# A change to a kernel

A Trainium2 kernel in raw Bass. Each change is traced through the code before it is run; then its result is given, and at the end why.

## The inputs

The reference program's inputs, by name, type and shape:

~~~text
x: float32 [8, 256, 1024]
itok_B_0_2: int32 [8]
itok_B_0_23: int32 [8]
L0_cond_W: float32 [1024, 1024]
L0_cond_lora_A: float32 [5, 1024, 32]
L0_cond_lora_B_w: float32 [1024, 32]
L1_cond_W: float32 [1024, 1024]
L1_cond_b: float32 [1024]
L1_cond_lora_As: float32 [32, 1024, 16]
L1_cond_lora_Bs: float32 [32, 16, 1024]
~~~

## The kernel

This version passes the check below. Parts that the changes do not touch are left out, as marked.

~~~python
from contextlib import ExitStack
import concourse.bass as bass
from concourse import mybir
ACT = mybir.ActivationFunctionType
ALU = mybir.AluOpType
F32 = mybir.dt.float32
F32R = mybir.dt.float32r
T = 512
NK = 8
NO = 8
R = 32
NB = 6
NRAW = 3
LOAD_RATE = 245.0
WARM = 9
S0, S1 = 16.0 / 32.0, 32.0 / 16.0
PASSES = ((0, 0), (0, 1), (1, 0))
ORDER = (("A11", "B11"), ("A12", "B21"), ("S1", "T1"), ("S4", "B22"), ("S2", "T2"), ("S3", "T3"), ("A22", "T4"))
class Token:
    def __init__(self):
        self.sem = self.value = self.end = None
        self.due = 1e9
        self.made = False
class Job:
    def __init__(self, lane, waits, emit, token, took):
        self.lane, self.waits, self.emit, self.token, self.took = lane, waits, emit, token, took
        self.due = 1e9
        self.kb = 0
class Plan:
    def __init__(self):
        self.jobs = []
    def put(self, lane, waits, emit, token, took):
        for t in waits:
            assert t.made
        token.made = True
        self.jobs.append(Job(lane, list(waits), emit, token, took))
    def rehearse(self, first_matmul):
        now = first_matmul
# ... lines 39 to 51 left out
        order = {n: [] for n in lanes}
        waiting = {n: list(j) for n, j in lanes.items()}
        def ready(job):
            if any(t.end is None for t in job.waits):
                return None
            return max([0.0] + [t.end for t in job.waits])
        while at_pe < len(tensor) or any(waiting.values()):
            best = None
            for n in waiting:
                found = [(max(free[n], r), j.due, i, j) for i, j in enumerate(waiting[n]) for r in [ready(j)] if r is not None]
                if found:
                    soonest = min(f[0] for f in found)
# ... lines 64 to 84 left out
        return order, tensor
def wait_all(eng, waits, done):
    for t in waits:
        if done.get(t.sem, 0) < t.value:
            done[t.sem] = t.value
            eng.wait_ge(t.sem, t.value)
def bass_blocks(nc, x, labels, w0, a0, b0, w1, bias, a1, b1, out):
    ctx = ExitStack()
    with ctx:
        def sb(name, shape, dt, where=None):
            return (where or ctx).enter_context(nc.sbuf_tensor(name, shape, dt))
        def sem(name):
            return ctx.enter_context(nc.semaphore(name))
        wb = {n: sb("w_" + n, [128, 4, 512], F32) for n in ("A11", "A12", "A21", "B11", "B12", "B21", "B22")}
        bstk_home = ExitStack()
        wb["A22"] = sb("w_A22", [128, 4, 512], F32, bstk_home)
        bstk_home.close()
        bstk = [sb(f"bstk{n}", [128, 1024], F32R) for n in range(2)]
        mb = {n: sb("m_" + n, [128, 4, 512], F32) for n in ("11", "12", "21", "22")}
        small = ExitStack()
        a1s = [sb(f"a1{j}", [128, NK, 128], F32R, small) for j in "hl"]
        a1raw = sb("a1raw", [128, 8, NK, 16], F32, small)
        b0s = sb("b0s", [128, NK, 4, R], F32R, small)
        ct = [sb(f"ct{j}", [128, 512], F32R, small) for j in "hl"]
        b0raw = sb("b0raw", [128, NK, R], F32, small)
        small.close()
        keep = {n: sb("keep_" + n, [128, 4, 512], F32) for n in ("w", "s1", "s5")}
        ar = [[sb(f"ar{h}{j}", [128, 4, 4, 128], F32R) for j in "hl"] for h in range(2)]
        br = [sb(f"br{j}", [128, NB, 512], F32R) for j in "hl"]
        side = [sb(f"side{j}", [128, 2, 512], F32R) for j in "hl"]
        astk = sb("astk", [128, 2, NK, 128], F32R)
        ctile = sb("ctile", [128, NK, 128], F32)
        fsrc = sb("fsrc", [128, 128], F32R)
        fstk = sb("fstk", [128, 2, 128], F32R)
        dstk = sb("dstk", [128, 1024], F32R)
        temps = ExitStack()
        dtmp = [sb(f"dtmp{n}", [R, 512], F32, temps) for n in range(3)]
        temps.close()
        pstk = [[sb(f"pstk{n}{l}", [128, T], F32R) for l in range(2)] for n in range(2)]
        raw = [sb(f"raw{n}", [128, 512], F32) for n in range(NRAW)]
        ones = sb("ones", [128, 128], F32)
        eye = sb("eye", [128, 128], F32)
        eye_r = sb("eye_r", [128, 128], F32R)
        bias_t = sb("bias_t", [128, NO], F32)
        label_t = sb("label_t", [1, 16], mybir.dt.int32)
        ps = [ctx.enter_context(nc.psum_tensor(f"ps{i}", [128, 512], F32)) for i in range(8)]
        s_pe, s_act, s_dve, s_pool = sem("s_pe"), sem("s_act"), sem("s_dve"), sem("s_pool")
        s_tile = {(n, k): sem(f"s_{n}{k}") for n in wb for k in range(4)}
        s_keep = {(n, k): sem(f"s_{n}{k}") for n in keep for k in range(4)}
        s_raw = [sem(f"s_raw{n}") for n in range(NRAW)]
        s_a1, s_b0, s_lab, s_bias = sem("s_a1"), sem("s_b0"), sem("s_lab"), sem("s_bias")
        counts, tokens, label = {}, {}, {}
        plan = Plan()
        def tk(*name):
            return tokens.setdefault(name, Token())
        def alias(name, other):
            tokens[name] = tk(*other)
        def act(waits, emit, token, took):
            plan.put("act", waits, emit, token, took)
        def dve(waits, emit, token, took):
            plan.put("dve", waits, emit, token, took)
        def pool(waits, emit, token, took):
            plan.put("pool", waits, emit, token, took)
        def transfer(waits, pairs, s, token, kb, numbers=(), top=0, count=1):
            def emit(eng):
                for i in numbers:
                    if i not in label:
                        label[i] = eng.value_load(label_t[:, i:i + 1], min_val=0, max_val=top)
                for dst, src in pairs():
                    eng.dma_start(dst, src).then_inc(s, 16)
            plan.put("sp", list(waits) + ([tk("labels")] if numbers else []), emit, token, 0.45 * count)
            plan.jobs[-1].kb = kb
            counts[s] = counts.get(s, 0) + 16 * count
            token.sem, token.value = s, counts[s]
        bank_free = {}
        def pe(out_ap, lhs, rhs, start, waits=(), name=None):
            n = 1
            for s in rhs.shape[1:]:
                n *= s
            plan.put("pe", waits, (out_ap, lhs, rhs, start), tk(*name) if name else Token(), max(n / 2400 + 0.0133, 0.107))
            plan.jobs[-1].named = bool(name)
        def take(bank):
            return bank_free.pop(bank, [])
        tk("warm").made, tk("warm").end = True, 4.0
        dve([], lambda e: e.memset(fstk[:, :, :].bitcast(F32), 0.0), tk("fzero"), 0.3)
        dve([], lambda e: e.memset(ones[:, :], 1.0), tk("ones"), 0.2)
        pool([tk("ones")], lambda e: e.affine_select(
            eye[:, :], ones[:, :], [[-1, 128]], ALU.is_equal, 0.0, base=0, channel_multiplier=1), tk("eye"), 0.4)
        act([tk("eye")], lambda e: e.activation(eye_r[:, :], eye[:, :], ACT.Copy), tk("eye_r"), 0.3)
        dve([], lambda e: e.memset(astk[:, :, :, 64:128].bitcast(F32), 0.0), tk("zero"), 0.9)
        transfer([], lambda: [(label_t[:, :], labels)], s_lab, tk("labels"), 1)
        plan.jobs[-1].due = 3.0
        transfer([], lambda: [(bias_t[:, :], bias)], s_bias, tk("bias"), 4)
        where = {}
        def split(waits, spare, src, hi, lo, h, l, wide=1, scale=1.0):
            act(waits + spare, lambda e: e.activation(hi, src, ACT.Copy, scale=scale), h, 0.2 + 0.43 * wide)
            dve([h], lambda e: e.tensor_tensor(lo, src, hi.bitcast(F32), ALU.subtract), l, 0.15 + 0.54 * wide)
        def same(name, ks):
            for k in ks[1:]:
                alias(name + (k,), name + (ks[0],))
            return tk(*name, ks[0])
        def split_a(n, ks):
            stage, name = n // 7, ORDER[n % 7][0]
            part = slice(ks[0], ks[-1] + 1)
            src = where[stage, name][:, part, :].rearrange("p k (o c) -> p o k c", o=4)
            spare = [] if n < 2 else [tk("ct", 0, 0)] if n == 2 else [tk("P", n - 2, 3)]
            hi, lo = (ar[n % 2][j][:, :, part, :] for j in range(2))
            split([tk("f", stage, name, k) for k in ks], spare, src, hi, lo, same(("A", 0, n), ks), same(("A", 1, n), ks), len(ks))
        def slot(n, k):
            return (4 * n + k) % NB
        def split_b(n, ks):
            stage, name = n // 7, ORDER[n % 7][1]
            src = where[stage, name][:, ks[0]:ks[-1] + 1, :]
            used = [4 * n + k - NB for k in ks]
            spare = [tk("Bk", m // 4, m % 4) for m in used if m >= 0]
            hi, lo = (br[j][:, slot(n, ks[0]):slot(n, ks[-1]) + 1, :] for j in range(2))
            split([tk("f", stage, name, k) for k in ks], spare, src, hi, lo, same(("B", 0, n), ks), same(("B", 1, n), ks), len(ks))
        def b_tile(n, k, j):
            return br[j][:, slot(n, k), :]
        PAIRS = ((0, 1), (2, 3))
        def split_operands(n, groups=PAIRS):
            for ks in groups:
                split_b(n, ks)
                split_a(n, ks)
        def combine(stage, name, one, other, op, place, spare, groups=PAIRS):
            where[stage, name] = place
            for ks in groups:
                part = slice(ks[0], ks[-1] + 1)
                ins = [where[stage, b][:, part, :] for b in (one, other)]
                dve([tk("f", stage, b, k) for b in (one, other) for k in ks] + [t for k in ks for t in spare(k)],
                    lambda e, part=part, ins=ins: e.tensor_tensor(place[:, part, :], ins[0], ins[1], op),
                    same(("f", stage, name), ks), 0.15 + 0.54 * len(ks))
        def side_tiles(stage, name, ks, spare):
            src = where[stage, name][:, ks[0]:ks[-1] + 1, :]
            hi, lo = (side[j][:, :, :] for j in range(2))
            split([tk("f", stage, name, k) for k in ks], spare, src, hi, lo, same(("side", 0, stage), ks), same(("side", 1, stage), ks), len(ks))
        def xbank(stage, i):
            return 4 * (stage % 2) + i
        def ybank(stage, i):
            return 4 - 4 * (stage % 2) + i
        def bank_of(n, i):
            stage, p = n // 7, n % 7
            if p in (0, 4, 5, 6):
                return xbank(stage, i)
            turn = (0, 1, 0, 1) if stage == 0 else (1, 3, 1, 3) if p == 2 else (0, 1, 3, 0)
            return ybank(stage, turn[i])
        def step(n, i, k, end=None):
            p, bank = n % 7, bank_of(n, i)
            for a, b in PASSES:
                begins = k == 0 and (a, b) == (0, 0)
                waits = [tk("A", a, n, k), tk("B", b, n, k)]
                if begins:
                    waits = (take(bank) if p < 4 else [tk("kept", n - 4 if p == 4 else n - 1, i)]) + waits
                last_one = (a, b) == (1, 0)
                name = end if last_one and end else ("Bk", n, k) if last_one and i == 3 and n else None
                pe(ps[bank][:, :], ar[n % 2][a][:, i, k, :], b_tile(n, k, b), begins and p < 4, waits, name)
        def tile(n, i, keep_it=False):
            for k in range(4):
                step(n, i, k, ("P", n, i) if k == 3 else None)
            if i == 3:
                alias(("Bk", n, 3), ("P", n, 3))
            if keep_it:
                kept(n, i, tk("P", n, i))
        def store(stage, block, i, c, a, done, cols):
            transfer([done], lambda: [(out[2 * (stage - 1) + c, 4 * a + i][:, cols], keep[block][:, i, cols])], s_keep[block, i],
                     tk("stored", stage, block, i, c, a), 256)
        def kept(n, i, done, half=None):
            stage, p, bank = n // 7, n % 7, bank_of(n, i)
            cols = slice(0, 512) if half is None else slice(256 * half, 256 * half + 256)
            z = ps[bank][:, cols]
            token = tk("kept", n, i) if half is None else tk("kept", n, i, half)
            s1, s5, w = (where[b, stage][:, i, cols] for b in ("s1", "s5", "w"))
            def add(waits, dst, other, a):
                if stage == 0:
                    dve(waits, lambda e: e.tensor_tensor(dst, z, other, ALU.add), token, 0.72)
                else:
                    dve(waits + [tk("bias")], lambda e: e.scalar_tensor_tensor(
                        out=dst, in0=z, scalar=bias_t[:, 4 * a + i:4 * a + i + 1], in1=other, op0=ALU.add, op1=ALU.add), token, 0.76)
            def matrix(name):
                for s in (1, 2):
                    tokens["f", s, name, i] = token
            if p == 0:
                spare = {0: [], 1: [tk("tr", 1)], 2: [tk("stored", 1, "s1", i, 0, 1)] if stage == 2 else []}[stage]
                act([done] + spare, lambda e: e.activation(s1, z, ACT.Copy), token, 0.65)
            elif p == 1:
                add([done, tk("kept", n - 1, i)], s1, s1, 0)
                bank_free[bank] = [token]
                if stage == 0:
                    matrix("A11")
                else:
                    store(stage, "s1", i, 0, 0, token, cols)
            elif p == 2:
                spare = {0: [], 1: [tk("tr", 1)], 2: [tk("stored", 1, "s5", i, 1, 1)] if stage == 2 else []}[stage]
                act([done] + spare, lambda e: e.activation(s5, z, ACT.Copy), token, 0.65)
                bank_free[bank] = [token]
            elif p == 3:
                used = [tk("B", 1, n - 1, i), tk("f", stage, "T2", i)]
                dve([done, tk("kept", n - 1, i)] + used, lambda e: e.tensor_tensor(w, z, s5, ALU.add), token, 0.72)
                bank_free[bank] = [token]
            elif p == 4:
                add([done, tk("kept", n - 1, i)], w, w, 0)
                if stage == 0:
                    matrix("A21")
                else:
                    store(stage, "w", i, 1, 0, token, cols)
            elif p == 5:
                add([done] + ([tk("s5b", stage, i)] if stage else [tk("kept", n - 2, i)]), s5, s5, 1)
                if stage == 0:
                    matrix("A22")
                else:
                    store(stage, "s5", i, 1, 1, token, cols)
            else:
                if stage == 0:
                    act([done], lambda e: e.activation(mb["21"][:, i, :], z, ACT.Copy), token, 0.65)
                    matrix("A12")
                else:
                    act([done, tk("bias"), tk("stored", stage, "s1", i, 0, 0)], lambda e: e.activation(
                        s1, z, ACT.Identity, bias=bias_t[:, 4 + i:5 + i]), token, 0.7)
                    store(stage, "s1", i, 0, 1, token, cols)
                bank_free[bank] = [token]
# ... lines 305 to 309 left out
        def sum_s1(stage):
            place = where[stage, "A21"]
            combine(stage, "S1", "A21", "A22", ALU.add, place, lambda k: [])
        def sum_s2_s4(stage):
            if stage == 0:
                old2, old4 = (lambda k: [tk("A", 1, 0, k)]), (lambda k: [tk("A", 1, 1, k)])
            else:
                old2 = lambda k: [tk("A", 1, 4, k), tk("f", 0, "S3", k), tk("f", 0, "S4", k)]
                old4 = lambda k: [tk("A", 1, 3, k)]
            combine(stage, "S2", "S1", "A11", ALU.subtract, wb["A11"], old2)
            combine(stage, "S4", "A12", "S2", ALU.subtract, wb["A12"], old4)
        def sum_s3(stage):
            old = (lambda k: [tk("A", 1, 2, k), tk("f", 0, "S2", k)]) if stage == 0 else (lambda k: [tk("A", 1, 5, k)])
            combine(stage, "S3", "A22", "S2", ALU.subtract, wb["A21"], old)
        def sum_t1(stage, groups=PAIRS):
            old = {0: lambda k: [], 1: lambda k: [tk("tr", 1)], 2: lambda k: [tk("stored", 1, "w", k, 1, 0)]}[stage]
            combine(stage, "T1", "B12", "B11", ALU.subtract, where["w", stage], old, groups)
        def sum_t2(stage):
            old = (lambda k: [tk("side", 1, stage, k)]) if stage else (lambda k: [])
            combine(stage, "T2", "B22", "T1", ALU.subtract, where[stage, "B12"], old)
        def sum_t3(stage):
            combine(stage, "T3", "T2", "B11", ALU.subtract, where[stage, "B11"], lambda k: [tk("B", 1, 7 * stage, k)])
        def sum_t4(stage):
            combine(stage, "T4", "B21", "T2", ALU.subtract, where[stage, "B21"], lambda k: [tk("B", 1, 7 * stage + 1, k)])
        def load_w(name, k):
            a, b = int(name[1]) - 1, int(name[2]) - 1
            src = w0[4 * b + k, a] if name[0] == "A" else w1[4 * a + k, b]
            where[0, name] = wb[name]
            diag = name in ("A11", "A22", "B11", "B22")
            loaded = tk("loaded", name, k) if diag else tk("f", 0, name, k)
            transfer([], lambda: [(wb[name][:, k, :], src)], s_tile[name, k], loaded, 256)
            if diag:
                block = wb[name][:, k, 128 * k:128 * k + 128]
                dve([loaded, tk("eye")], lambda e: e.tensor_tensor(block, block, eye[:, :], ALU.add), tk("f", 0, name, k), 0.3)
# ... lines 344 to 356 left out
        def a1_part(h):
            return [a1s[j][:, 4 * h:4 * h + 4, :].rearrange("p k (s r) -> p s k r", s=8) for j in range(2)]
# ... lines 359 to 370 left out
        def down(bank, n, h, start, end, more=()):
            for k in range(4):
                for j in range(2):
                    first = k == 0 and j == 0
                    name = end if (k, j) == (3, 1) else ("Bk", n, k) if n == 0 and j == 1 else None
                    pe(ps[bank][:, :], b0s[:, 4 * h + k, :, :].rearrange("p q r -> p (q r)"), b_tile(n, k, j), first and start,
                       (take(bank) if first and start else list(more) if first else []) + [tk("b0l"), tk("B", j, n, k)], name)
        def across(bank, h, moving, marks, start, ks, end):
            rows = 4 * (h > 0)
            for k in ks:
                for a, b in PASSES:
                    first = k == 0 and (a, b) == (0, 0)
                    pe(ps[bank][:, :], a1s[a][:, rows + k, :], moving(k, b), first and start,
                       (take(bank) if first and start else []) + [tk("a1", a, h)] + marks(k, b),
                       end if k == ks[-1] and (a, b) == (1, 0) else None)
        def left_ring(n):
            return (lambda k, j: ar[n % 2][j][:, :, k, :]), (lambda k, j: [tk("A", j, n, k)])
        def rows_sum(bank, done, cols, dst, name, spare):
            act([done] + spare, lambda e: e.activation(dtmp[0][:, cols], ps[bank][R:2 * R, cols], ACT.Copy), tk("t", *name), 0.6)
            dve([tk("t", *name)], lambda e: e.tensor_tensor(dst, ps[bank][0:R, cols], dtmp[0][:, cols], ALU.add), tk("sum", *name), 0.7)
        def four_rows(src, dst, ready, name):
            for q in (0, 1, 3):
                act([ready], lambda e, q=q: e.activation(dst[q * R:(q + 1) * R, :], src, ACT.Copy, scale=S0), tk("four", q, *name), 0.65)
            dve([tk("four", 0, *name)], lambda e: e.scalar_tensor_tensor(
                out=dst[2 * R:3 * R, :], in0=src, scalar=S0, in1=dst[0:R, :].bitcast(F32), op0=ALU.mult, op1=ALU.subtract), tk("four", 2, *name), 0.7)
        def four_done(*name):
            return [tk("four", q, *name) for q in range(4)]
        def ct_split(bank, done, half):
            spare = [tk("tr", 0)] if half else []
            act([done] + spare, lambda e: e.activation(ct[0][:, :], ps[bank][:, :], ACT.Copy), tk("ct_h", half), 0.65)
            dve([tk("ct_h", half)], lambda e: e.tensor_tensor(ct[1][:, :], ps[bank][:, :], ct[0][:, :].bitcast(F32), ALU.subtract), tk("ct_l", half), 0.72)
            bank_free[bank] = [tk("ct_l", half)]
        def ct_turn(bank, half):
            for i in range(4):
                for j in range(2):
                    pe(ps[bank][:, 128 * i:128 * i + 128], ct[j][:, 128 * i:128 * i + 128], eye_r[:, :], j == 0,
                       (take(bank) if i == 0 and j == 0 else []) + [tk("ct_h", half), tk("ct_l", half), tk("eye_r")],
                       ("tr", half) if (i, j) == (3, 1) else None)
            act([tk("tr", half)], lambda e: e.activation(
                ctile[:, 4 * half:4 * half + 4, :], ps[bank][:, :].rearrange("p (k r) -> p k r", k=4), ACT.Copy), tk("ctile", half), 0.65)
            bank_free[bank] = [tk("ctile", half)]
        Y = [ybank(0, i) for i in range(4)]
# ... lines 413 to 429 left out
        bank_free[Y[1]] = [tk("sum", "f")]
# ... lines 431 to 438 left out
        bank_free[Y[3]] = [tk("sum", "d", 0)]
# ... lines 440 to 455 left out
        def side_across(ks):
            across(Y[3], 2, lambda k, j: side[j][:, k % 2, :], lambda k, j: [tk("side", j, 0, k)], False, ks, ("sx", ks[-1]))
# ... lines 458 to 468 left out
        bank_free[Y[2]] = [tk("sum", "d2")]
        dve([tk("sum", "d2")], lambda e: e.tensor_tensor(dtmp[2][:, :], dtmp[2][:, :], dtmp[1][:, :], ALU.add), tk("sum", "d", 1), 0.7)
        four_rows(dtmp[2][:, :], dstk[:, 512:1024], tk("sum", "d", 1), ("d", 1))
        tile(3, 2, True)
        ct_turn(Y[3], 1)
# ... lines 474 to 478 left out
        def load_x(stage, name):
            old = took_by[name]
            place = where[stage - 1, old]
            where[stage, name] = place
            home = [h for h in wb if wb[h] is place][0]
            b, c = int(name[1]) - 1, int(name[2]) - 1
            n = 7 * (stage - 1)
            for k in range(4):
                spare = {"B12": [tk("B", 1, n + 4, k), tk("f", stage - 1, "T3", k), tk("f", stage - 1, "T4", k)],
                         "B22": [tk("B", 1, n + 3, k), tk("f", stage - 1, "T2", k)],
                         "B11": [tk("B", 1, n + 5, k)], "B21": [tk("B", 1, n + 6, k)]}[old]
                transfer(spare, lambda k=k: [(place[:, k, :], x[2 * (stage - 1) + c, 4 * b + k])], s_tile[home, k],
                         tk("f", stage, name, k), 256)
        n_raw = [0]
        raw_free = [[]] * NRAW
        def load_raw(parts, count, name, numbers, top):
            s = n_raw[0] % NRAW
            n_raw[0] += 1
            transfer(raw_free[s], lambda: parts(raw[s]), s_raw[s], tk("raw", *name), 256, numbers, top, count)
            return s
        def load_a0(c):
            def parts(s):
                view = s[:, :].rearrange("p (b f) -> p b f", b=2)
                return [(view[:, b], a0[bass.ds(label[2 * c + b], 1)].rearrange("s p f -> (s p) f")) for b in range(2)]
            s = load_raw(parts, 2, ("a0", c), (2 * c, 2 * c + 1), 4)
            src = raw[s][:, :].rearrange("p (m r) -> p m r", r=R)
            view = astk[:, :, :, :].rearrange("p b k f -> p (b k) f")
            spare = [tk("zero")] + ([tk("la", c - 1)] if c else [])
            split([tk("raw", "a0", c)], spare, src, view[:, :, 0:R], view[:, :, R:2 * R], tk("ah", c), tk("al", c))
            raw_free[s] = [tk("al", c)]
            for b in range(2):
                src = ctile[:, :, 16 * (2 * c + b):16 * (2 * c + b) + 16]
                hi, lo = (astk[:, b, :, 64 + R * j + 16 * b:80 + R * j + 16 * b] for j in range(2))
                split([tk("ctile", 0), tk("ctile", 1)], spare, src, hi, lo, tk("ach", c, b), tk("ac", c, b), 0.25)
            spare = [tk("lf", c - 1)] if c else [tk("warm")]
            for b in range(2):
                src = fsrc[:, 16 * (2 * c + b):16 * (2 * c + b) + 16]
                dst = fstk[:, b, 64 + 16 * b:80 + 16 * b]
                pool(four_done("f") + spare, lambda e, dst=dst, src=src: e.tensor_copy(dst, src), tk("fc", c, b), 0.3)
        def load_b1(c):
            for h in range(2):
                def parts(s, h=h):
                    found = []
                    for b in range(2):
                        src = b1[bass.ds(label[8 + 2 * c + b], 1), h].rearrange("s r f -> (s r) f")
                        found += [(s[q * R + b * 16:q * R + b * 16 + 16, :], src) for q in range(4)]
                    return found
                s = load_raw(parts, 8, ("b1", c, h), (8 + 2 * c, 9 + 2 * c), 31)
                if c < 2:
                    spare = [t for k in range(4) for t in (tk("A", 1, 6, k), tk("f", 0, "S3", k), tk("f", 0, "S1", k), tk("side", 1, 0, k))]
                else:
                    spare = [tk("z", 1, "21" if c == 2 else "22", 3)]
                hi = bstk[c % 2][:, 512 * h:512 * (h + 1)]
                lo = bstk[c % 2][2 * R:3 * R, 512 * h:512 * (h + 1)]
                act([tk("raw", "b1", c, h)] + spare, lambda e, hi=hi, s=s: e.activation(hi, raw[s][:, :], ACT.Copy, scale=S1), tk("bh", c, h), 0.65)
                dve([tk("bh", c, h)], lambda e, lo=lo, s=s: e.scalar_tensor_tensor(
                    out=lo, in0=raw[s][2 * R:3 * R, :], scalar=S1, in1=lo.bitcast(F32), op0=ALU.mult, op1=ALU.subtract), tk("bl", c, h), 0.7)
                raw_free[s] = [tk("bl", c, h)]
        def low_a(c, bank, ks, moving, marks):
            for k in ks:
                for j in range(2):
                    for b in range(2):
                        first, end = (k, j, b) == (0, 0, 0), (k, j, b) == (NK - 1, 1, 1)
                        cols = slice(256 * b, 256 * b + 256)
                        ready = [tk(m, c) for m in ("ah", "al")] + [tk(m, c, s) for m in ("ach", "ac") for s in range(2)]
                        pe(ps[bank][:, cols], astk[:, b, k, :], moving(k, j)[:, cols], first,
                           (take(bank) + ready if first else []) + marks(k, j),
                           ("la", c) if end else ("lk", c, k) if (j, b) == (1, 1) else None)
        def low_rows(c, l, done, bank):
            dst, q = pstk[c % 2][l], 2 * l
            spare = [tk("z", 1, "21" if c == 2 else "22", 3)] if c >= 2 else four_done("d", 1) + [tk("sum", "d", 1)]
            g = [ps[bank][(q + n) * R:(q + n + 1) * R, :] for n in range(2)]
            act([done] + spare, lambda e: e.activation(dst[0:R, :], g[0], ACT.Copy), tk("p", 0, l, c), 0.6)
            act([done] + spare, lambda e: e.activation(dst[2 * R:3 * R, :], g[0], ACT.Copy), tk("p", 2, l, c), 0.6)
            dve([done] + spare, lambda e: e.tensor_copy(dst[3 * R:4 * R, :], g[1]), tk("p", 3, l, c), 0.6)
            dve([tk("p", 0, l, c), tk("p", 2, l, c)], lambda e: e.tensor_tensor(
                dst[R:2 * R, :], g[0], dst[0:R, :].bitcast(F32), ALU.subtract), tk("p", 1, l, c), 0.7)
        def rows_done(l, c):
            return [tk("p", q, l, c) for q in range(4)]
        def low_f(c, bank):
            for b in range(2):
                cols = slice(256 * b, 256 * b + 256)
                pe(ps[bank][:, cols], fstk[:, b, :], pstk[c % 2][0][:, cols], False,
                   [tk("fc", c, 0), tk("fc", c, 1)] + rows_done(0, c), ("lf", c) if b == 1 else None)
            low_rows(c, 1, tk("lf", c), bank)
            bank_free[bank] = rows_done(1, c)
        def low_b(stage, c, a, i, bank, start, name):
            o, chunk = 4 * a + i, 2 * (stage - 1) + c
            pe(ps[bank][:, :], dstk[:, 128 * o:128 * (o + 1)], pstk[c][0][:, :], start,
               (take(bank) if start else []) + four_done("d", a) + rows_done(0, chunk))
            pe(ps[bank][:, :], bstk[c][:, 128 * o:128 * (o + 1)], pstk[c][1][:, :], False,
               rows_done(1, chunk) + [tk("bh", chunk, a), tk("bl", chunk, a)], name)
        def x_ring(n, base):
            return (lambda k, j: b_tile(n, k - base, j)), (lambda k, j: [tk("B", j, n, k - base)])
        def x_side(stage):
            return (lambda k, j: side[j][:, k % 2, :]), (lambda k, j: [tk("side", j, stage, k)])
        def run_stage(stage):
            n, last = 7 * stage, stage == 2
            c0, c1 = 2 * (stage - 1), 2 * (stage - 1) + 1
            y = [ybank(stage, i) for i in range(4)]
            side_free = [tk("sx", 3)] if stage == 1 else [tk("lk", c0 - 1, 2), tk("lk", c0 - 1, 3)]
            side_tiles(stage, "B12", (0, 1), side_free)
            for i in range(3):
                tile(n, i, True)
            low_a(c0, y[2], range(4), *x_ring(n, 0))
            tile(n, 3, True)
            split_operands(n + 1)
            low_a(c0, y[2], range(4, 8), *x_ring(n + 1, 4))
            low_rows(c0, 0, tk("la", c0), y[2])
            tile(n + 1, 0)
            if stage == 1:
                sum_s2_s4(1)
            tile(n + 1, 1)
            low_f(c0, y[2])
            load_a0(c1)
            tile(n + 1, 2)
            for i in range(4):
                if i == 3:
                    tile(n + 1, 3)
                low_b(stage, 0, 0, i, bank_of(n + 1, i), False, ("z", stage, "11", i))
                kept(n + 1, i, tk("z", stage, "11", i))
            split_operands(n + 2)
            tile(n + 2, 0, True)
            low_a(c1, y[2], (0, 1), *x_side(stage))
            side_tiles(stage, "B12", (2, 3), [tk("lk", c1, 1)])
            sum_t2(stage)
            tile(n + 2, 1, True)
            tile(n + 2, 2, True)
            low_a(c1, y[2], (2, 3), *x_side(stage))
            tile(n + 2, 3, True)
            split_operands(n + 3)
            low_a(c1, y[2], range(4, 8), *x_ring(n + 3, 4))
            low_rows(c1, 0, tk("la", c1), y[2])
            tile(n + 3, 0)
            tile(n + 3, 1)
            low_f(c1, y[2])
            sum_t3(stage)
            if stage == 1:
                sum_s3(1)
                load_a0(c1 + 1)
            sum_t4(stage)
            tile(n + 3, 2)
            for i in range(4):
                if i == 3:
                    tile(n + 3, 3)
                low_b(stage, 1, 0, i, bank_of(n + 3, i), False, ("z", stage, "12", i))
                kept(n + 3, i, tk("z", stage, "12", i))
            split_operands(n + 4)
            tile(n + 4, 0, True)
            for i, bank in enumerate((y[1], y[3], y[2], y[0])):
                low_b(stage, 1, 1, i, bank, True, ("z", stage, "22", i))
                s5 = keep["s5"][:, i, :]
                dve([tk("z", stage, "22", i), tk("kept", n + 3, i)], lambda e, s5=s5, bank=bank: e.tensor_tensor(
                    s5, ps[bank][:, :], s5, ALU.add), tk("s5b", stage, i), 0.72)
                bank_free[bank] = [tk("s5b", stage, i)]
            if stage == 1:
                load_b1(3)
            for i in range(1, 4):
                tile(n + 4, i, True)
            split_operands(n + 5)
            if not last:
                load_x(stage + 1, "B21")
                load_x(stage + 1, "B11")
            for i in range(4):
                tile(n + 5, i, True)
            split_operands(n + 6)
            if not last:
                load_x(stage + 1, "B12")
                load_x(stage + 1, "B22")
                sum_t1(stage + 1)
            for i in range(4):
                tile(n + 6, i)
                low_b(stage, 0, 1, i, xbank(stage, i), False, ("z", stage, "21", i))
                for half in ((0, 1) if last and i == 3 else (None,)):
                    kept(n + 6, i, tk("z", stage, "21", i), half)
            if not last:
                load_b1(2)
                split_operands(n + 7)
        split_operands(4)
        for i in range(4):
            tile(4, i, True)
        split_operands(5)
        load_x(1, "B21")
        load_x(1, "B11")
        for i in range(4):
            tile(5, i, True)
        split_operands(6)
# ... lines 666 to 674 left out
        split_operands(7)
        for name in ("S1", "S2", "S3", "S4"):
            where[2, name] = {"S1": mb["12"], "S2": wb["A11"], "S3": wb["A21"], "S4": wb["A12"]}[name]
        run_stage(1)
        for name in ("S1", "S2", "S3", "S4"):
            for k in range(4):
                tokens["f", 2, name, k] = tk("f", 1, name, k)
        run_stage(2)
        order, tensor = plan.rehearse(5.0)
        for name, s in (("act", s_act), ("dve", s_dve), ("pool", s_pool)):
            for count, job in enumerate(order[name]):
                job.token.sem, job.token.value = s, count + 1
        count = 1
# ... lines 688 to 692 left out
        def run(eng, name, s):
            done = {}
            for job in order[name]:
                wait_all(eng, job.waits, done)
                job.emit(eng).then_inc(s, 1)
        with nc.Block() as block:
            @block.sync
            def _(eng):
                done = {}
                for job in order["sp"]:
                    wait_all(eng, job.waits, done)
                    job.emit(eng)
                for s in s_keep.values():
                    eng.wait_ge(s, counts[s])
            @block.scalar
            def _(eng):
                run(eng, "act", s_act)
            @block.vector
            def _(eng):
                run(eng, "dve", s_dve)
            @block.gpsimd
            def _(eng):
                run(eng, "pool", s_pool)
            @block.tensor
            def _(eng):
                done = {}
                wait_all(eng, [tk("fzero")], done)
                zeros = fstk[:, 0, :]
                for i in range(WARM):
                    ins = eng.matmul(ps[7][:, :], zeros, zeros.unsqueeze(1).to_broadcast([128, 4, 128]), start=True, stop=True)
                ins.then_inc(s_pe, 1)
                for job in tensor:
                    wait_all(eng, job.waits, done)
                    out_ap, lhs, rhs, first = job.emit
                    ins = eng.matmul(out_ap, lhs, rhs, start=first, stop=False, skip_group_check=True)
                    if job.named:
                        ins.then_inc(s_pe, 1)
def kernel(x, itok_B_0_2, itok_B_0_23, L0_cond_W, L0_cond_lora_A, L0_cond_lora_B_w,
# ... lines 731 to 734 left out
    def down(a, r):
        a = np.asarray(a)
        n = a.shape[0]
        return np.ascontiguousarray(a.reshape(n, NK, 128, r).transpose(0, 2, 1, 3)).reshape(n, 128, NK * r)
# ... lines 739 to 752 left out
    args = {n: nc.dram_tensor(f"in_{n}", a.shape, mybir.dt.from_np(a.dtype), kind="ExternalInput").ap()
            for n, a in arrays.items()}
    out = nc.dram_tensor("out_z", (4, NO, 128, T), F32, kind="ExternalOutput").ap()
# ... lines 756 to 760 left out
~~~

## The check

Each version is built for the chip and then run in the instruction-level simulator with its race detector on. The run must end, and the outputs must be finite and agree with the reference within bounds. A version can fail by a data race, a semaphore race, a deadlock, NaN or inf, wrong values, a read of memory that it has not written, or a refusal by the build. The simulator fills memory that was never written with NaN and refuses most reads of bytes that still belong to an earlier tile.

## Change 1, to the kernel above

~~~diff
--- before.py
+++ after.py
@@ -120,7 +120,9 @@
         temps = ExitStack()
         dtmp = [sb(f"dtmp{n}", [R, 512], F32, temps) for n in range(3)]
         temps.close()
-        pstk = [[sb(f"pstk{n}{l}", [128, T], F32R) for l in range(2)] for n in range(2)]
+        pstk = [[sb(f"pstk{n}{l}", [128, T // (l + 1)], F32R) for l in range(2)] for n in range(2)]
+        tail_rows = sb("tail_rows", [128, 1], F32)
+        less_tail = sb("less_tail", [128, 1], F32)
         raw = [sb(f"raw{n}", [128, 512], F32) for n in range(NRAW)]
         ones = sb("ones", [128, 128], F32)
         eye = sb("eye", [128, 128], F32)
@@ -171,7 +173,9 @@
         pool([tk("ones")], lambda e: e.affine_select(
             eye[:, :], ones[:, :], [[-1, 128]], ALU.is_equal, 0.0, base=0, channel_multiplier=1), tk("eye"), 0.4)
         act([tk("eye")], lambda e: e.activation(eye_r[:, :], eye[:, :], ACT.Copy), tk("eye_r"), 0.3)
-        dve([], lambda e: e.memset(astk[:, :, :, 64:128].bitcast(F32), 0.0), tk("zero"), 0.9)
+        dve([tk("eye")], lambda e: e.tensor_reduce(tail_rows[:, :], eye[:, :].rearrange("p (q h r) -> p h q r", q=4, h=2)[:, 1],
+                                                   mybir.AxisListType.XY, ALU.add), tk("tail_rows"), 0.2)
+        act([tk("tail_rows")], lambda e: e.activation(less_tail[:, :], tail_rows[:, :], ACT.Copy, scale=-1.0), tk("less_tail"), 0.3)
         transfer([], lambda: [(label_t[:, :], labels)], s_lab, tk("labels"), 1)
         plan.jobs[-1].due = 3.0
         transfer([], lambda: [(bias_t[:, :], bias)], s_bias, tk("bias"), 4)
@@ -503,25 +507,30 @@
             s = load_raw(parts, 2, ("a0", c), (2 * c, 2 * c + 1), 4)
             src = raw[s][:, :].rearrange("p (m r) -> p m r", r=R)
             view = astk[:, :, :, :].rearrange("p b k f -> p (b k) f")
-            spare = [tk("zero")] + ([tk("la", c - 1)] if c else [])
+            spare = [tk("la", c - 1)] if c else []
             split([tk("raw", "a0", c)], spare, src, view[:, :, 0:R], view[:, :, R:2 * R], tk("ah", c), tk("al", c))
             raw_free[s] = [tk("al", c)]
             for b in range(2):
                 src = ctile[:, :, 16 * (2 * c + b):16 * (2 * c + b) + 16]
-                hi, lo = (astk[:, b, :, 64 + R * j + 16 * b:80 + R * j + 16 * b] for j in range(2))
-                split([tk("ctile", 0), tk("ctile", 1)], spare, src, hi, lo, tk("ach", c, b), tk("ac", c, b), 0.25)
+                hi = astk[:, b, :, 64:112].rearrange("p k (n r) -> p k n r", n=3)
+                lo = astk[:, b, :, 112:128]
+                act([tk("ctile", 0), tk("ctile", 1)] + spare, lambda e, hi=hi, src=src: e.activation(
+                    hi, src.unsqueeze(2).to_broadcast([128, NK, 3, 16]), ACT.Copy), tk("ach", c, b), 0.52)
+                dve([tk("ach", c, b)], lambda e, hi=hi, lo=lo, src=src: e.tensor_tensor(
+                    lo, src, hi[:, :, 0, :].bitcast(F32), ALU.subtract), tk("ac", c, b), 0.3)
             spare = [tk("lf", c - 1)] if c else [tk("warm")]
             for b in range(2):
                 src = fsrc[:, 16 * (2 * c + b):16 * (2 * c + b) + 16]
-                dst = fstk[:, b, 64 + 16 * b:80 + 16 * b]
-                pool(four_done("f") + spare, lambda e, dst=dst, src=src: e.tensor_copy(dst, src), tk("fc", c, b), 0.3)
+                dst = fstk[:, b, 64:112].rearrange("p (n r) -> p n r", n=3)
+                pool(four_done("f") + spare, lambda e, dst=dst, src=src: e.tensor_copy(
+                    dst, src.unsqueeze(1).to_broadcast([128, 3, 16])), tk("fc", c, b), 0.3)
         def load_b1(c):
             for h in range(2):
                 def parts(s, h=h):
                     found = []
                     for b in range(2):
                         src = b1[bass.ds(label[8 + 2 * c + b], 1), h].rearrange("s r f -> (s r) f")
-                        found += [(s[q * R + b * 16:q * R + b * 16 + 16, :], src) for q in range(4)]
+                        found += [(s[64 * b + 16 * q:64 * b + 16 * q + 16, :], src) for q in range(4)]
                     return found
                 s = load_raw(parts, 8, ("b1", c, h), (8 + 2 * c, 9 + 2 * c), 31)
                 if c < 2:
@@ -529,11 +538,13 @@
                 else:
                     spare = [tk("z", 1, "21" if c == 2 else "22", 3)]
                 hi = bstk[c % 2][:, 512 * h:512 * (h + 1)]
-                lo = bstk[c % 2][2 * R:3 * R, 512 * h:512 * (h + 1)]
                 act([tk("raw", "b1", c, h)] + spare, lambda e, hi=hi, s=s: e.activation(hi, raw[s][:, :], ACT.Copy, scale=S1), tk("bh", c, h), 0.65)
-                dve([tk("bh", c, h)], lambda e, lo=lo, s=s: e.scalar_tensor_tensor(
-                    out=lo, in0=raw[s][2 * R:3 * R, :], scalar=S1, in1=lo.bitcast(F32), op0=ALU.mult, op1=ALU.subtract), tk("bl", c, h), 0.7)
-                raw_free[s] = [tk("bl", c, h)]
+                for b in range(2):
+                    rows = slice(64 * b + 32, 64 * b + 48)
+                    lo = bstk[c % 2][rows, 512 * h:512 * (h + 1)]
+                    dve([tk("bh", c, h)], lambda e, lo=lo, s=s, rows=rows: e.scalar_tensor_tensor(
+                        out=lo, in0=raw[s][rows, :], scalar=S1, in1=lo.bitcast(F32), op0=ALU.mult, op1=ALU.subtract), tk("bl", c, h, b), 0.7)
+                raw_free[s] = [tk("bl", c, h, 0), tk("bl", c, h, 1)]
         def low_a(c, bank, ks, moving, marks):
             for k in ks:
                 for j in range(2):
@@ -544,30 +555,51 @@
                         pe(ps[bank][:, cols], astk[:, b, k, :], moving(k, j)[:, cols], first,
                            (take(bank) + ready if first else []) + marks(k, j),
                            ("la", c) if end else ("lk", c, k) if (j, b) == (1, 1) else None)
-        def low_rows(c, l, done, bank):
-            dst, q = pstk[c % 2][l], 2 * l
-            spare = [tk("z", 1, "21" if c == 2 else "22", 3)] if c >= 2 else four_done("d", 1) + [tk("sum", "d", 1)]
-            g = [ps[bank][(q + n) * R:(q + n + 1) * R, :] for n in range(2)]
-            act([done] + spare, lambda e: e.activation(dst[0:R, :], g[0], ACT.Copy), tk("p", 0, l, c), 0.6)
-            act([done] + spare, lambda e: e.activation(dst[2 * R:3 * R, :], g[0], ACT.Copy), tk("p", 2, l, c), 0.6)
-            dve([done] + spare, lambda e: e.tensor_copy(dst[3 * R:4 * R, :], g[1]), tk("p", 3, l, c), 0.6)
-            dve([tk("p", 0, l, c), tk("p", 2, l, c)], lambda e: e.tensor_tensor(
-                dst[R:2 * R, :], g[0], dst[0:R, :].bitcast(F32), ALU.subtract), tk("p", 1, l, c), 0.7)
-        def rows_done(l, c):
-            return [tk("p", q, l, c) for q in range(4)]
+        def pstk_spare(c):
+            return [tk("z", 1, "21" if c == 2 else "22", 3)] if c >= 2 else four_done("d", 1) + [tk("sum", "d", 1)]
+        def rows_u(c, done, bank):
+            dst = pstk[c % 2][0]
+            g = [ps[bank][n * R:(n + 1) * R, :] for n in range(2)]
+            act([done] + pstk_spare(c), lambda e: e.activation(dst[0:R, :], g[0], ACT.Copy), tk("u", 0, c), 0.6)
+            act([done] + pstk_spare(c), lambda e: e.activation(dst[2 * R:3 * R, :], g[0], ACT.Copy), tk("u", 2, c), 0.6)
+            dve([done] + pstk_spare(c), lambda e: e.tensor_copy(dst[3 * R:4 * R, :], g[1]), tk("u", 3, c), 0.6)
+            dve([tk("u", 0, c), tk("u", 2, c)], lambda e: e.tensor_tensor(
+                dst[R:2 * R, :], g[0], dst[0:R, :].bitcast(F32), ALU.subtract), tk("u", 1, c), 0.7)
+        def u_done(c):
+            return [tk("u", q, c) for q in range(4)]
+        def rows_p(c, done, bank):
+            for b in range(2):
+                cols = slice(256 * b, 256 * b + 256)
+                first, second = (pstk[c % 2][1][64 * b + 32 * n:64 * b + 32 * n + 32, :] for n in range(2))
+                twice, other = (ps[bank][64 + 32 * n:96 + 32 * n, cols] for n in range(2))
+                act([done] + pstk_spare(c), lambda e, first=first, twice=twice: e.activation(first, twice, ACT.Copy), tk("p", 0, b, c), 0.4)
+                act([done] + pstk_spare(c), lambda e, second=second, other=other: e.activation(second, other, ACT.Copy), tk("p", 2, b, c), 0.4)
+                dve([tk("p", 0, b, c), tk("less_tail")], lambda e, first=first, twice=twice, b=b: e.scalar_tensor_tensor(
+                    out=first, in0=first.bitcast(F32), scalar=less_tail[64 * b:64 * b + 32, :], in1=twice, op0=ALU.mult, op1=ALU.add),
+                    tk("p", 1, b, c), 0.45)
+        def p_done(c):
+            return [tk("p", q, b, c) for q in range(3) for b in range(2)]
         def low_f(c, bank):
             for b in range(2):
                 cols = slice(256 * b, 256 * b + 256)
                 pe(ps[bank][:, cols], fstk[:, b, :], pstk[c % 2][0][:, cols], False,
-                   [tk("fc", c, 0), tk("fc", c, 1)] + rows_done(0, c), ("lf", c) if b == 1 else None)
-            low_rows(c, 1, tk("lf", c), bank)
-            bank_free[bank] = rows_done(1, c)
-        def low_b(stage, c, a, i, bank, start, name):
-            o, chunk = 4 * a + i, 2 * (stage - 1) + c
-            pe(ps[bank][:, :], dstk[:, 128 * o:128 * (o + 1)], pstk[c][0][:, :], start,
-               (take(bank) if start else []) + four_done("d", a) + rows_done(0, chunk))
-            pe(ps[bank][:, :], bstk[c][:, 128 * o:128 * (o + 1)], pstk[c][1][:, :], False,
-               rows_done(1, chunk) + [tk("bh", chunk, a), tk("bl", chunk, a)], name)
+                   [tk("fc", c, 0), tk("fc", c, 1)] + u_done(c), ("lf", c) if b == 1 else None)
+            rows_p(c, tk("lf", c), bank)
+            bank_free[bank] = p_done(c)
+        def low_b(stage, c, a, tiles, banks, start, name):
+            chunk = 2 * (stage - 1) + c
+            for i, bank in zip(tiles, banks):
+                o = 4 * a + i
+                pe(ps[bank][:, :], dstk[:, 128 * o:128 * (o + 1)], pstk[c][0][:, :], start,
+                   (take(bank) if start else []) + four_done("d", a) + u_done(chunk))
+            for turn in range(2):
+                for n in range(2):
+                    b, o = (n + turn) % 2, 4 * a + tiles[n]
+                    rows, cols = slice(64 * b, 64 * b + 64), slice(256 * b, 256 * b + 256)
+                    pe(ps[banks[n]][:, cols], bstk[c][rows, 128 * o:128 * (o + 1)], pstk[c][1][rows, :], False,
+                       p_done(chunk) + [tk("bh", chunk, a), tk("bl", chunk, a, 0), tk("bl", chunk, a, 1)],
+                       name + (tiles[n],) if turn else None)
+                    plan.jobs[-1].took = 0.065
         def x_ring(n, base):
             return (lambda k, j: b_tile(n, k - base, j)), (lambda k, j: [tk("B", j, n, k - base)])
         def x_side(stage):
@@ -584,7 +616,7 @@
             tile(n, 3, True)
             split_operands(n + 1)
             low_a(c0, y[2], range(4, 8), *x_ring(n + 1, 4))
-            low_rows(c0, 0, tk("la", c0), y[2])
+            rows_u(c0, tk("la", c0), y[2])
             tile(n + 1, 0)
             if stage == 1:
                 sum_s2_s4(1)
@@ -592,11 +624,12 @@
             low_f(c0, y[2])
             load_a0(c1)
             tile(n + 1, 2)
-            for i in range(4):
-                if i == 3:
+            for two in PAIRS:
+                if two == (2, 3):
                     tile(n + 1, 3)
-                low_b(stage, 0, 0, i, bank_of(n + 1, i), False, ("z", stage, "11", i))
-                kept(n + 1, i, tk("z", stage, "11", i))
+                low_b(stage, 0, 0, two, [bank_of(n + 1, i) for i in two], False, ("z", stage, "11"))
+                for i in two:
+                    kept(n + 1, i, tk("z", stage, "11", i))
             split_operands(n + 2)
             tile(n + 2, 0, True)
             low_a(c1, y[2], (0, 1), *x_side(stage))
@@ -608,7 +641,7 @@
             tile(n + 2, 3, True)
             split_operands(n + 3)
             low_a(c1, y[2], range(4, 8), *x_ring(n + 3, 4))
-            low_rows(c1, 0, tk("la", c1), y[2])
+            rows_u(c1, tk("la", c1), y[2])
             tile(n + 3, 0)
             tile(n + 3, 1)
             low_f(c1, y[2])
@@ -618,15 +651,18 @@
                 load_a0(c1 + 1)
             sum_t4(stage)
             tile(n + 3, 2)
-            for i in range(4):
-                if i == 3:
+            for two in PAIRS:
+                if two == (2, 3):
                     tile(n + 3, 3)
-                low_b(stage, 1, 0, i, bank_of(n + 3, i), False, ("z", stage, "12", i))
-                kept(n + 3, i, tk("z", stage, "12", i))
+                low_b(stage, 1, 0, two, [bank_of(n + 3, i) for i in two], False, ("z", stage, "12"))
+                for i in two:
+                    kept(n + 3, i, tk("z", stage, "12", i))
             split_operands(n + 4)
             tile(n + 4, 0, True)
-            for i, bank in enumerate((y[1], y[3], y[2], y[0])):
-                low_b(stage, 1, 1, i, bank, True, ("z", stage, "22", i))
+            turn = (y[1], y[3], y[2], y[0])
+            for two in PAIRS:
+                low_b(stage, 1, 1, two, [turn[i] for i in two], True, ("z", stage, "22"))
+            for i, bank in enumerate(turn):
                 s5 = keep["s5"][:, i, :]
                 dve([tk("z", stage, "22", i), tk("kept", n + 3, i)], lambda e, s5=s5, bank=bank: e.tensor_tensor(
                     s5, ps[bank][:, :], s5, ALU.add), tk("s5b", stage, i), 0.72)
@@ -646,11 +682,18 @@
                 load_x(stage + 1, "B12")
                 load_x(stage + 1, "B22")
                 sum_t1(stage + 1)
-            for i in range(4):
-                tile(n + 6, i)
-                low_b(stage, 0, 1, i, xbank(stage, i), False, ("z", stage, "21", i))
-                for half in ((0, 1) if last and i == 3 else (None,)):
-                    kept(n + 6, i, tk("z", stage, "21", i), half)
+            tile(n + 6, 0)
+            tile(n + 6, 1)
+            for two in PAIRS:
+                low_b(stage, 0, 1, two, [xbank(stage, i) for i in two], False, ("zb", stage, "21"))
+            kept(n + 6, 0, tk("zb", stage, "21", 0))
+            kept(n + 6, 1, tk("zb", stage, "21", 1))
+            tile(n + 6, 2)
+            kept(n + 6, 2, tk("P", n + 6, 2))
+            tile(n + 6, 3)
+            for half in ((0, 1) if last else (None,)):
+                kept(n + 6, 3, tk("P", n + 6, 3), half)
+            alias(("z", stage, "21", 3), ("P", n + 6, 3))
             if not last:
                 load_b1(2)
                 split_operands(n + 7)
~~~

### Trace

1. Hunks in order.
 - pstk: the l=1 tiles go from [128,512] to [128,256]; new `tail_rows` and `less_tail`, [128,1] each.
 - The astk memset ("zero") goes; a DVE reduce of `eye` and an ACT copy take its place.
 - load_a0: astk columns 64:112 and 112:128 and fstk columns 64:112 are laid out anew.
 - load_b1: rows become 64b+16q; there are two `bl` tokens per half.
 - low_rows is divided into rows_u (tokens "u") and rows_p (tokens "p"); low_b takes tile pairs and K=64 row halves.
 - run_stage: low_b for "11", "12" and "22" goes in pairs.
 - The last product (n+6): low_b for all four xbanks now comes after tiles 0 and 1 and before tiles 2 and 3; ("z",stage,"21",3) becomes an alias of ("P",n+6,3).

2. Space: two pstk tiles lose 1024 bytes per partition each, and the new tiles are tiny. Closed.

3. Does `less_tail` hold the right mask? The view `"p (q h r) -> p h q r"`, q=4, h=2, gives r=16. Index 1 keeps columns 16..31, 48..63, 80..95 and 112..127, so the sum is 1 where p%32 >= 16 and 0 elsewhere. The reduce waits on `tk("eye")` and the ACT copy on "tail_rows". rows_p waits on "less_tail". Both writers precede the first read, and reducing along the free dimension suits VectorE.

4. Is astk fully written without the memset? Columns 0:32 and 32:64 come from "ah" and "al" for both b. For each b, `64:112` gets three copies of hi and `112:128` gets lo. That is all 128 columns. low_a's first matmul waits on ah, al, ach and ac for both b, so no byte is left unwritten. fstk keeps its "fzero" memset, so columns 0:64 and 112:128 stay zero.

5. Do the products still agree? For batch b, PSUM rows 64:112 hold three copies of the hi product plus f, and 112:128 hold the lo product. rows_p copies 64:96 into `first` and 96:128 into `second`. The DVE step leaves rows 0:16 as `twice` (factor 0) and makes rows 16:32 `twice - hi`. The rows of each half are hi, rest, hi, lo product. bstk rows 64b+16q are hi, hi, rest, hi, the rest lying at 64b+32..64b+47, which matches `rows`. The four products are the old ones, and starts 32 and 96 are quadrant starts. The DVE step has one PSUM tensor input. Values agree.

6. Do the K=64 row tiles collide in PSUM? For tiles (0,1) the order is: rows 0 to bank 0, rows 64 to bank 1, rows 64 to bank 0, rows 0 to bank 1. The Trainium skill's PSUM page says different row tiles must not access one bank at the same time. The third matmul shares its row group with the second, which starts after the first and streams the same 256 columns; the fourth comes after the third. Neighbours are always in different banks, so no overlap in one bank shows. Each name sits on the turn-1 matmul, and matmuls complete in program order, so it covers both halves.

7. "11" and "12" pairs: pair (0,1) uses y0 and y1, after tile i=2 in y3. kept(n+1,0) sets `bank_free` for y0 before `tile(n + 1, 3)` takes it. "22" starts y1, y3, y2 and y0 with `take(bank)`, y2's list being p_done. Ordered.

8. Reuse of pstk[0] and bstk[0] by chunk 2: the wait is ("z",1,"21",3), now P(n+6,3). That matmul is issued after all the "21" low_b matmuls and so completes after them. The alias is made before `load_b1(2)`, so the `t.made` assert holds. For chunk 3, ("z",1,"22",3) is on the last matmul of its second pair. Closed.

9. Last product: is each xbank free when low_b writes it? `low_b(stage, 0, 1, two, [xbank(stage, i) for i in two], False, ...)` runs for (2,3) before `tile(n + 6, 2)`. xbank(stage,i) also holds product n+5, which `kept(n+5,i)` reads on DVE through `add([done] + ...)` with z = ps[bank]. The wait for that read is in step(): p=6, `[tk("kept", n - 4 if p == 4 else n - 1, i)]`, on the tile's first matmul. For i=2 and 3 that matmul now comes after low_b.

10. Does low_b carry the wait itself? With start False its dstk matmul waits on `[] + four_done("d", a) + u_done(chunk)`; the bstk matmuls wait on p_done, bh and bl. All of these belong to work many products earlier. None names kept(n+5,2) or kept(n+5,3).

11. Could another PE wait cover it, since s_dve counts in DVE order? tile(n+6,0) and tile(n+6,1) wait on kept(n+5,0), kept(n+5,1) and the A and B tokens of n+6. The latest DVE one is likely B lo for ks (2,3). split_b(n+6) waits on ring slots 4(n+6)+k-6, for k=3 that is Bk(n+5,1), named in tile(n+5,3) after 6 of its 12 matmuls. By then P(n+5,2) is done, so kept(n+5,2) was ready first and probably sits earlier on DVE. Bank 2 is likely covered through that count.

12. Bank 3: after Bk(n+5,1) six matmuls of about 0.227 remain, so P(n+5,3) comes 1.36 later. The ACT hi split takes 0.2+0.86=1.06, so B lo is ready sooner than kept(n+5,3). The rehearsal looks for the soonest start, which puts B lo ahead of kept(n+5,3). Part of rehearse is left out, so this DVE order is inferred. PE's wait for B lo then does not include kept(n+5,3), and no later PE wait before low_b reaches it: tile(n+6,1) brings only older tokens.

13. So PE accumulates dstk and bstk products into xbank(stage,3) while DVE's read of that bank by kept(n+5,3) has no semaphore before it. tile(n+6,3)'s wait on kept(n+5,3) comes too late. In time the read likely ends some 5 µs before the write, after two tiles, so the numbers might come out right; but nothing orders the pair. It occurs in both stages, and in stage 2 little other DVE work could disturb the order.

14. Remaining: in the n+6 block, kept(0) and kept(1) wait on "zb", which follows P(n+6,0) and P(n+6,1). kept(2) and kept(3) wait on P, which follows low_b. `take` for the next stage still gets its `bank_free`. Closed.

15. Weighing: layout, values and reuse hold. The one fault is the moved low_b, which left behind the wait on kept(n+5,3). A race detector that follows semaphores should report PE's write against DVE's read of that PSUM bank. A pass would need the left-out part of rehearse to place B lo after kept(n+5,3). The forecast is a data race.

Verdict before the run: it fails with a data race (chance of passing: 12 in 100).

### Result

The version failed with a data race.

~~~text
PsumBankConflict: PSUM bank conflict (core 0): DVE READ(ps2) and the earlier Activation READ(ps2) both use PSUM bank 2, partitions 64-95, and nothing orders them: the earlier instruction is Activation instruction #103 and engine DVE is only synchronized with Activation instructions through #102.
Prior Instruction I-770 : ACT Activation out=[dt.float32r@pstk01_set+16384:[[256, 32], [1, 256]]] in=[dt.float32@ps2_set+33024:[[512, 32], [1, 256]], 0, 1, 0] func=ActivationFunctionType.Copy  update:S[s_act]++1
Current Instruction I-1286 : DVE TensorScalarPtr wait:S[s_act]>=102 out=[dt.float32r@pstk01_set:[[256, 32], [1, 256]]] in=[dt.float32@pstk01_set:[[256, 32], [1, 256]], dt.float32@less_tail_set:[[1, 32], [1, 1]], dt.float32@ps2_set+32768:[[512, 32], [1, 256]]] op0=AluOpType.mult reverse0=False op1=AluOpType.add reverse1=False apply_transpose=False is_tensor_scalar_addr=False is_scalar_tensor_tensor=True is_tensor_tensor_scan=False negate_second_output=False  update:S[s_dve]++1
~~~

## Trying a fix

The message sets DVE's read of ps2, partitions 64-95, against Activation #103. Activation's input offset 33024 = 64*512 + 256 is `twice` for b=1; DVE's 32768 = 64*512 is `twice` for b=0. In `rows_p` the DVE step waits, of the two `twice` copies, only on its own `tk("p", 0, b, c)`, so it is synchronized through #102 and may read the quadrant while #103 does. Disjoint columns do not separate them. Change 1 set this off by dividing the copy by `b`; the old subtraction waited on both copies. Both DVE steps must wait on both `twice` copies, which must be planned first because `put` asserts `t.made`. Separately, the moved "21" `low_b` lacks the ordering of steps 9 to 13: it needs `kept(n+5,i)` before its first write to each xbank.

~~~diff
--- before.py
+++ after.py
@@ -569,4 +569,5 @@
             return [tk("u", q, c) for q in range(4)]
         def rows_p(c, done, bank):
+            halves = []
             for b in range(2):
                 cols = slice(256 * b, 256 * b + 256)
@@ -575,5 +576,7 @@
                 act([done] + pstk_spare(c), lambda e, first=first, twice=twice: e.activation(first, twice, ACT.Copy), tk("p", 0, b, c), 0.4)
                 act([done] + pstk_spare(c), lambda e, second=second, other=other: e.activation(second, other, ACT.Copy), tk("p", 2, b, c), 0.4)
-                dve([tk("p", 0, b, c), tk("less_tail")], lambda e, first=first, twice=twice, b=b: e.scalar_tensor_tensor(
+                halves.append((b, first, twice))
+            for b, first, twice in halves:
+                dve([tk("p", 0, 0, c), tk("p", 0, 1, c), tk("less_tail")], lambda e, first=first, twice=twice, b=b: e.scalar_tensor_tensor(
                     out=first, in0=first.bitcast(F32), scalar=less_tail[64 * b:64 * b + 32, :], in1=twice, op0=ALU.mult, op1=ALU.add),
                     tk("p", 1, b, c), 0.45)
@@ -587,10 +590,10 @@
             rows_p(c, tk("lf", c), bank)
             bank_free[bank] = p_done(c)
-        def low_b(stage, c, a, tiles, banks, start, name):
+        def low_b(stage, c, a, tiles, banks, start, name, more=()):
             chunk = 2 * (stage - 1) + c
             for i, bank in zip(tiles, banks):
                 o = 4 * a + i
                 pe(ps[bank][:, :], dstk[:, 128 * o:128 * (o + 1)], pstk[c][0][:, :], start,
-                   (take(bank) if start else []) + four_done("d", a) + u_done(chunk))
+                   (take(bank) if start else []) + list(more) + four_done("d", a) + u_done(chunk))
             for turn in range(2):
                 for n in range(2):
@@ -686,5 +689,6 @@
             tile(n + 6, 1)
             for two in PAIRS:
-                low_b(stage, 0, 1, two, [xbank(stage, i) for i in two], False, ("zb", stage, "21"))
+                low_b(stage, 0, 1, two, [xbank(stage, i) for i in two], False, ("zb", stage, "21"),
+                      [tk("kept", n + 5, i) for i in two])
             kept(n + 6, 0, tk("zb", stage, "21", 0))
             kept(n + 6, 1, tk("zb", stage, "21", 1))
~~~

Both `twice` copies now finish before either DVE read of partitions 64-95, while the `other` copies stay in partitions 96-127. The "21" products wait for the DVE reads of the banks they enter. All added tokens are made earlier and depend on no later matmul, so no cycle arises. The remaining risks are the K=64 row tiles meeting in one bank and the left-out scheduling lines; both weigh less than the closed faults. Chance of passing: 77 in 100.

The patched version failed with a data race.

~~~text
PsumBankConflict: PSUM bank conflict (core 0): PE WRITE(ps0) and the earlier PE WRITE(ps0) both use PSUM bank 0, partitions 0-31, and nothing orders them: the earlier instruction is PE instruction #578 and engine PE is only synchronized with PE instructions through #563. PSUM collision: two Tensor Engine matmuls from different row tiles (stationary operands at SBUF partitions 0 and 64, tiling mode 64x128) write the same PSUM bank quadrant (partitions 0-127 and 0-127) without ordering. The PE array runs different row tiles of one tiling mode concurrently; on trn2 this is NRT error 1004 (PSUM_COLLISION) at 4 or more fp32 columns per matmul and silently wrong sums at 1-2 columns. Order the two with a semaphore wait, or put them on different banks. (neuron-cc's scheduler fences such pairs, in a pass concourse does not run; Tile serializes the accesses to each PSUM bank.)
[cut]
~~~

### A second try, on top of the first

The bank conflict between Activation and DVE no longer shows; another fault that it hid does. PE writes ps0 twice from row tiles at SBUF partitions 0 and 64. The earlier write is #578, but PE is synchronized only through #563. The rest of the message is cut. For pair (0,1), change 1's `low_b` issues rows 0 to bank 0, rows 64 to bank 1, rows 64 to bank 0, then rows 0 to bank 1. Queue order lets different row tiles overlap, so step 6's alternation of banks orders neither bank's two writes. Different columns do not help. A repair has to complete both turn-0 matmuls before turn 1. Naming them adds the increments, and waiting on both tokens counts both. Placed in `low_b`, it mends all four blocks.

~~~diff
--- before.py
+++ after.py
@@ -601,6 +601,7 @@
                     rows, cols = slice(64 * b, 64 * b + 64), slice(256 * b, 256 * b + 256)
                     pe(ps[banks[n]][:, cols], bstk[c][rows, 128 * o:128 * (o + 1)], pstk[c][1][rows, :], False,
-                       p_done(chunk) + [tk("bh", chunk, a), tk("bl", chunk, a, 0), tk("bl", chunk, a, 1)],
-                       name + (tiles[n],) if turn else None)
+                       p_done(chunk) + [tk("bh", chunk, a), tk("bl", chunk, a, 0), tk("bl", chunk, a, 1)]
+                       + ([tk("half", *name, t) for t in tiles] if turn else []),
+                       (name if turn else ("half",) + name) + (tiles[n],))
                     plan.jobs[-1].took = 0.065
         def x_ring(n, base):
~~~

Turn 1 starts only after both turn-0 increments, so each bank's second row tile follows its first. Both tokens are made before the waits and come from earlier PE jobs, so no cycle forms. The left-out numbering likely counts every named matmul, including the new ones. The main risks are how the left-out rehearsal handles a PE wait on PE, and a later conflict not yet reached. Chance of passing: 80 in 100.

The patched version passed the check.

The run confirms that the two bank conflicts no longer show; the patched version was not run on a chip. It orders more than needed. "A repair has to complete both turn-0 matmuls before turn 1" is false: each turn-1 matmul needs only its own bank's turn-0 matmul, so the first of them waits on one matmul more than it needs. The `kept(n+5,i)` waits rest on left-out `rehearse` lines, and no run tested them alone.

## Why change 1 failed

Two rules decide the case, both on the Trainium skill's PSUM page. First, two different engines may not use one bank and quadrant together, reads and disjoint columns included. The earlier `low_rows` was protected: its DVE subtract waited on `tk("p", 0, l, c), tk("p", 2, l, c)`, every ACT read of that quadrant.

Second, TensorE matmuls from different row tiles may not write one bank at the same time, and software has to order them. The earlier `low_b` gave each bank one `bstk` matmul over all 128 rows, so it had no two row tiles to order. Change 1 gave each bank two, at rows 0 and 64.

A chip would be harmed where the accesses overlap: that page measures ScalarE-read with VectorE-read as `PSUM_COLLISION` with wrong data, and the same error for two row tiles writing one bank and quadrant at 4 or more fp32 columns. Change 1 was not run there.

The trace in hindsight. The forecast of a data race was right. The cause was wrong: steps 9 to 13 chose the moved `low_b`, while the first message names `rows_p`. Step 15, "The one fault is the moved low_b", is false. Step 5 went through the `rows_p` lines and checked values and operand legality, not the other trip's read of the same quadrant.

Step 6 quoted the right rule and then closed the doubt with "no overlap in one bank shows". It argued from start order and from neighbouring matmuls, but the first and third write one bank from different row tiles, and starting later is not waiting for completion. The second message reports that pair.

Steps 12, 13 and 15 rest on the partly left-out `rehearse`; their arithmetic recounts (1.36 against 1.06). No run reported the race on `kept(n+5,3)`, so whether it was there is unsettled. The patched version adds `[tk("kept", n + 5, i) for i in two]`, which orders those reads before `low_b`.

To carry over. When a PSUM evacuation is split by columns into loop trips shared by ScalarE and VectorE, check each VectorE access against every trip's ScalarE access to that bank and 32-partition quadrant, since disjoint columns do not separate them. When a matmul is split into row tiles of one tiling mode, put a semaphore wait or an explicit drain between two from different row tiles that write one bank and quadrant: queue order and a neighbour in another bank do not order them.
